# A change to a kernel

A Trainium2 kernel in raw Bass. Each change is traced through the code before it is run; then its result is given, and at the end why.

## The inputs

From the reference program:

~~~python
kernel_name = 'mk_perceiver_d1_seqx_r4_239a18'
~~~

The reference program's inputs, by name, type and shape:

~~~text
x: float32 [16, 64, 1024]
ctx_4096: float32 [16, 1024, 1024]
L0_xattn_x1_scale: float32 [1]
L0_xattn_x1_zp: float32 [1]
L0_xattn_x2_scale: float32 [1]
L0_xattn_x2_zp: float32 [1]
L0_attn_qkv_w: float32 [1024, 3072]
L0_attn_qkv_b: float32 [3072]
L0_attn_out_w: float32 [1024, 1024]
L0_attn_out_b: float32 [1024]
L0_ffn_W: float32 [1024, 1024]
L0_ffn_bias: float32 [1024]
L0_ffn_A: float32 [16, 16, 1024]
L0_ffn_Bf: float32 [16, 1024, 16]
L0_ffn_coeffs: float32 [16]
L0_ffn_scales: float32 [16]
~~~

## The kernel

This version passes the check below. Parts that the changes do not touch are left out, as marked.

~~~python
from contextlib import ExitStack
import numpy as np
import concourse.bass as bass
from concourse import mybir
P = 128
BATCH, SEQ, DM = 16, 64, 1024
CTX = 1024
HEADS, DH = 32, 32
HALF = DH // 2
PAIRS = BATCH // 2
KC = DM // P
NT = 512
RANK = 256
CHUNKS = 2 * CTX // P
GROUPS = 4
HPG = HEADS // GROUPS
EPS = 1e-5
MASK_SEL, MASK_VAL = 51.0, -1304.0
QMAX = 255.0
QMID = 128.0
XSC, WSC, CSC = 64.0, 64.0, 16.0
CODE_BASE = 1024.0
CODE_PAIR = 9.473556003354462e+21
RAW, RING = 2, 6
NEG_RSQRT_MAGIC = 0x5F3759DF - (1 << 22) - (1 << 31)
W_QKV, W_ALL = 24, 32
STATS_LINKS = 11
F32, F16 = mybir.dt.float32, mybir.dt.float16
I32, U8T = mybir.dt.int32, mybir.dt.uint8
ALU = mybir.AluOpType
ACT = mybir.ActivationFunctionType
AX = mybir.AxisListType
C_ID, C_COS, C_SIN, C_SCAL, C_END = 0, 128, 160, 192, 196
H_ID, H_SEL, H_MASK, H_END = 0, 128, 256, 320
def build(nc, x, ctx_in, consts, consts16, scal, qkv_w, out_w, bias_rows, out_bias, ffn_wt, ffn_bias, lora_a, lora_b, lora_w, out):
# ... lines 36 to 38 left out
    x2_dram = nc.dram_tensor("x2_scratch", (PAIRS, P, DM), F32, kind="Internal").ap()
    es = ExitStack()
    with es:
        def sb(name, shape, dt):
            return es.enter_context(nc.sbuf_tensor(name, shape, dt))
        def sem(name):
            return es.enter_context(nc.semaphore(name))
# ... lines 46 to 49 left out
        xa = sb("xa", [P, DM], F32)
# ... lines 51 to 58 left out
        at = sb("at", [P, 5 * DM], F32)
# ... lines 60 to 101 left out
        w32 = wq_l[:, :, :].rearrange("p k n -> p (k n)").bitcast(F32)
        wt = w32[:, 0:8 * DM].rearrange("p (k d) -> p k d", k=KC)
        w16 = wq_h[:, :, :].rearrange("p k n -> p (k n)")
        wf_h = w16[:, 0:8 * DM].rearrange("p (k d) -> p k d", k=KC)
        wf_l = w16[:, 8 * DM:16 * DM].rearrange("p (k d) -> p k d", k=KC)
        fbias = w16[:, 16 * DM:18 * DM].bitcast(F32)
        xs = [w16[:, (18 + 2 * n) * DM:(20 + 2 * n) * DM].bitcast(F32) for n in range(2)]
        wt_early = raw[:, :, :].rearrange("p r (h n) -> p (r h) n", n=NT)
        q1v = q1t[:, :, :, :, :].rearrange("p k b h t -> p (k b h t)")
        spare_code = spare[:, :].bitcast(F16).rearrange("p (h n) -> p h n", h=2)
        la = [[code[:, 2 * j + h, :] for h in range(2)] for j in range(2)]
        lb = [[code[:, 4 + h, :] for h in range(2)], [spare_code[:, h, :] for h in range(2)]]
        lora_stage = [raw[:, 0, :], raw[:, 1, :], q1v.bitcast(F32), lnt[:, :]]
        wt_lnt = lnt[:, :].rearrange("p (u n) -> p u n", u=2)
        yn_h = [xn_h[:, :, :], q1v[:, 0:DM].rearrange("p (k t) -> p k t", k=KC)]
        yn_l = [xn_l[:, :, :], q1v[:, DM:2 * DM].rearrange("p (k t) -> p k t", k=KC)]
        yo = [xa[:, :], outb[:, :]]
        D = [es.enter_context(nc.psum_tensor(f"dense{n}", [P, NT], F32)) for n in range(2)]
        T = [es.enter_context(nc.psum_tensor(f"turn{n}", [P, NT], F32)) for n in range(2)]
        S = [es.enter_context(nc.psum_tensor(f"score{n}", [P, NT], F32)) for n in range(2)]
        XX = es.enter_context(nc.psum_tensor("cross", [P, 2 * NT], F32))
        X = [XX[:, n * NT:(n + 1) * NT] for n in range(2)]
        s_scal = sem("s_scal")
        s_cst = sem("s_cst")
        s_c16 = sem("s_c16")
        s_ones = sem("s_ones")
        s_outb = sem("s_outb")
# ... lines 129 to 156 left out
        s_cp = sem("s_cp")
# ... lines 158 to 180 left out
        s_wt = [sem(f"s_wt{n}") for n in range(5)]
# ... lines 182 to 197 left out
        bias_low_stage = rope[:, 1, :].bitcast(F16)
        def above(value):
            return not isinstance(value, int) or value > 0
        qkt_slot = [0, 2, 1, 3]
        def order(i):
            return (0, 1, 2, 3, 4, 5) if isinstance(i, int) and i == 0 else (0, 2, 1, 3, 4, 5)
        def merge_unit(u):
            return u % KC, slice(u // KC * NT, (u // KC + 1) * NT)
        def wt_unit(u):
            k, cols = merge_unit(u)
            if u < 4:
                return wt_early[:, u, :]
            return wt_lnt[:, u - 4, :] if u < 6 else wt[:, k, cols]
        wt_load = {0: 0, 4: 1, 6: 2, 8: 3, 12: 4}
        def lora_parts(n):
            return la[n] if n < 2 else lb[n - 2]
        def staged(j):
            if j < KC:
                return v_stage[j]
            if j < 2 * KC:
                return o_stage[j - KC]
            if j < W_QKV:
                return value_stage[j - 2 * KC]
            return o_stage[j - W_QKV + 1] if j < W_ALL - 1 else spare_stage
        def chunk0_stage(c):
            return o_stage[c] if c < KC else k_stage[c - KC]
        def chunk1_stage(c):
            if 3 <= c < 7:
                return o_stage[c + 1]
            return slots[c if c < 3 else (c - 7) % 3].rearrange("p (a n) -> p a n", a=2)
        def weight_parts(j):
            kc, col = j % KC, j // KC
            both = wq[:, :, kc, col * DM:(col + 1) * DM] if col < 3 else wo[:, :, kc, :]
            return [both[:, n, :].rearrange("p (a n) -> p a n", a=2) for n in range(2)]
        @block.scalar
        def _(act):
# ... lines 234 to 236 left out
            def bias_high():
                act.wait_ge(s_brow, 48)
                act.activation(bias_t[:, :, :].rearrange("p a n -> p (a n)"), bias_stage, ACT.Copy, scale=WSC).then_inc(s_bhi, 1)
            def weight_hi(j):
                act.wait_ge(s_w[j], 16)
                if 2 * KC <= j < W_QKV:
                    act.wait_ge(s_wlo, j - 2 * KC + 1)
                elif j > W_QKV:
                    act.wait_ge(s_out, 2)
                    act.wait_ge(s_wlo, j)
                act.activation(weight_parts(j)[0], staged(j), ACT.Copy, scale=WSC).then_inc(s_whi, 1)
# ... lines 248 to 266 left out
            def x_high(i, e):
                act.wait_ge(s_xt, 2 * i + e + 1)
                act.activation(xn_h[:, 4 * e:4 * e + 4, :].rearrange("p k t -> p (k t)"), T[e][:, :],
                               ACT.Copy).then_inc(s_xh, 1)
            def a_high(i, e):
                act.wait_ge(s_at, 2 * i + e + 1)
                act.activation(q1t[:, 4 * e:4 * e + 4, :, 0, :],
                               T[e][:, :].rearrange("p (k b t) -> p k b t", k=4, b=2), ACT.Copy).then_inc(s_ah, 1)
            def qk_evac(i, j):
                act.wait_ge(s_qkt, 4 * i + j + 1)
                if j == 0 and not (isinstance(i, int) and i in (0, PAIRS - 1)):
                    act.wait_ge(s_xs, i + 2)
                act.activation(qkt[:, qkt_slot[order(i)[j]], :], T[j % 2][:, :], ACT.Copy).then_inc(s_qke, 1)
            def v_evac(i, n):
                act.wait_ge(s_qkv, 6 * i + 5 + n)
                act.activation(vv[:, n * NT:(n + 1) * NT], D[n][:, :], ACT.Copy, scale=1.0 / (XSC * WSC)).then_inc(s_v, 1)
            def exponent(i, g):
                act.wait_ge(s_sub, 4 * i + g + 1)
                act.activation(pr[:, g % 2, :], pr[:, g % 2, :], ACT.Exp).then_inc(s_exp, 1)
            def p_evac(i, g):
                act.wait_ge(s_pt, 4 * i + g + 1)
                if above(2 * i + g // 2):
                    act.wait_ge(s_pv, 2 * i + g // 2)
                act.activation(pt[:, g % 2, :], T[g % 2][:, :], ACT.Copy).then_inc(s_pte, 1)
            def c_high(i, half):
                act.wait_ge(s_pv, 2 * i + half + 1)
                ms, cols = slice(4 * half, 4 * half + 4), slice(half * NT // 2, (half + 1) * NT // 2)
                for b in range(2):
                    act.activation(c_h[:, ms, b * SEQ:(b + 1) * SEQ], S[b][:, cols].rearrange("p (m t) -> p m t", t=SEQ),
                                   ACT.Copy, scale=CSC).then_inc(s_ch, 1)
            def c_whole(half):
                act.wait_ge(s_pv, half + 1)
                ms, cols = slice(4 * half, 4 * half + 4), slice(half * NT // 2, (half + 1) * NT // 2)
                for b in range(2):
                    act.activation(c_full[:, ms, b * SEQ:(b + 1) * SEQ], S[b][:, cols].rearrange("p (m t) -> p m t", t=SEQ),
                                   ACT.Copy, scale=CSC * WSC).then_inc(s_cl, 1)
            def lora_high(n):
                act.wait_ge(s_lora[n], 16)
                if n == 0:
                    act.wait_ge(s_cmm, CHUNKS * PAIRS)
                if n == 2:
                    act.wait_ge(s_lws, 1)
                act.activation(lora_parts(n)[0], lora_stage[n], ACT.Copy,
                               scale=WSC if n < 2 else lw[:, n - 2, 0:1]).then_inc(s_lhi, 1)
            def merged_high(u):
                k, cols = merge_unit(u)
                if u == 0:
                    act.wait_ge(s_qkv, 6 * PAIRS)
                act.wait_ge(s_wsum, u + 1)
                act.activation(wf_h[:, k, cols], wt_unit(u), ACT.Copy, scale=WSC).then_inc(s_wfh, 1)
            def first_pair():
                def w(*js):
                    for j in js:
                        weight_hi(j)
                def q(*cs):
                    for c in cs:
                        quantise(1, c)
# ... lines 324 to 356 left out
            def next_pair(i, more, late=False):
                def q(*cs):
                    for c in cs:
                        quantise(i + 1, c)
                def w(j):
                    if late:
                        weight_hi(j)
                w(25)
                q(2, 3, 4)
                a_high(i + 1, 0)
                a_high(i + 1, 1)
                w(26)
                q(5, 6)
                w(27)
                qk_evac(i, 0)
                q(7, 8)
                w(28)
                qk_evac(i, 1)
                q(9)
                w(29)
                q(10, 11)
                w(30)
                exponent(i, 0)
                q(12)
                exponent(i, 1)
                q(13)
                qk_evac(i, 2)
                p_evac(i, 0)
                p_evac(i, 1)
                qk_evac(i, 3)
                q(14)
                w(31)
                v_evac(i, 0)
                q(15)
                exponent(i, 2)
                exponent(i, 3)
                c_high(i, 0)
                p_evac(i, 2)
                v_evac(i, 1)
                p_evac(i, 3)
                if more:
                    quantise(i + 2, 0)
                    quantise(i + 2, 1)
                c_high(i, 1)
                x_high(i + 1, 0)
                x_high(i + 1, 1)
            def last_pair(i):
# ... lines 404 to 409 left out
                qk_evac(i, 2)
                p_evac(i, 0)
                p_evac(i, 1)
                qk_evac(i, 3)
                v_evac(i, 0)
                exponent(i, 2)
                exponent(i, 3)
                c_high(i, 0)
                p_evac(i, 2)
                v_evac(i, 1)
                p_evac(i, 3)
                c_high(i, 1)
                for u in range(6):
                    merged_high(u)
            act.wait_ge(s_qc, 1)
            act.wait_ge(s_fill, 1)
            for c in range(4):
                quantise(0, c)
            a_high(0, 0)
            a_high(0, 1)
            bias_high()
            for c in range(4, CHUNKS):
                quantise(0, c)
            a_high(1, 0)
            a_high(1, 1)
# ... lines 435 to 438 left out
            first_pair()
            next_pair(1, True, True)
            with act.Fori(2, PAIRS - 2) as i:
                next_pair(i, True)
            next_pair(PAIRS - 2, False)
            last_pair(PAIRS - 1)
            def y_high(t, s):
                for e in range(2):
                    act.wait_ge(s_yt, 2 * t + e + 1)
                    act.activation(yn_h[s][:, 4 * e:4 * e + 4, :].rearrange("p k t -> p (k t)"), T[e][:, :],
                                   ACT.Copy).then_inc(s_yh, 1)
            y_high(0, 0)
            for u in range(6, 2 * KC):
                merged_high(u)
            y_high(1, 1)
            with act.Fori(1, PAIRS // 2) as j:
                for s in range(2):
                    y_high(2 * j + s, s)
        @block.sync
        def _(sp):
            def load_chunk(i, c):
                if isinstance(i, int) and i == 0:
                    sp.dma_start(chunk0_stage(c), ctx_v[0, c // KC, c % KC, :, :].rearrange("p (a n) -> p a n", a=2)).then_inc(s_ctx0[c], 16)
                    return
                n = c % 3
                if isinstance(i, int) and i == 1:
# ... lines 465 to 472 left out
                    sp.dma_start(chunk1_stage(c), ctx_v[i, c // KC, c % KC, :, :].rearrange("p (a n) -> p a n", a=2)).then_inc(s_ctx0[c], 16)
                    return
                if c == 2:
                    sp.wait_ge(s_xt, 2 * i)
# ... lines 477 to 497 left out
            def store_x2(i):
                sp.wait_ge(s_o, 2 * (i + 1))
                sp.dma_start(x2_dram[i, :, :], xb[:, :]).then_inc(s_st, 16)
# ... lines 501 to 524 left out
            def next_set(i, more):
                for c in range(2, 5):
                    load_chunk(i + 1, c)
                store_x2(i - 1)
                for c in range(5, CHUNKS):
                    load_chunk(i + 1, c)
                if more:
                    load_chunk(i + 2, 0)
                    load_chunk(i + 2, 1)
            with sp.Fori(1, PAIRS - 2) as i:
                next_set(i, True)
            next_set(PAIRS - 2, False)
            sp.wait_ge(s_u8, CHUNKS * PAIRS)
            wt_v = ffn_wt.rearrange("(k p) n -> p k n", p=P)
            def load_wt(n):
                ks = (slice(0, 4), slice(4, 6), slice(6, 8), slice(0, 4), slice(4, 8))[n]
                cols = slice(0, NT) if n < 3 else slice(NT, DM)
                sp.dma_start((wt_early, wt_lnt)[n] if n < 2 else wt[:, ks, cols], wt_v[:, ks, cols]).then_inc(s_wt[n], 16)
            for j in range(2):
                sp.dma_start(lora_stage[j], lora_a[j * P:(j + 1) * P, :]).then_inc(s_lora[j], 16)
            sp.dma_start(lw[:, :, :], lora_w.rearrange("(j p) c -> p j c", p=P)).then_inc(s_lw, 16)
            sp.wait_ge(s_cmm, CHUNKS * PAIRS)
            sp.dma_start(lora_stage[2], lora_b[0:P, :]).then_inc(s_lora[2], 16)
            sp.wait_ge(s_xt, 2 * PAIRS)
            sp.dma_start(lora_stage[3], lora_b[P:2 * P, :]).then_inc(s_lora[3], 16)
            store_x2(PAIRS - 2)
            sp.wait_ge(s_llo, 2)
            load_wt(0)
            sp.wait_ge(s_llo, 4)
            load_wt(1)
            sp.wait_ge(s_qkv, 6 * PAIRS)
            load_wt(2)
            sp.wait_ge(s_st, 32)
            for n in range(2):
                sp.dma_start(xs[n], x2_dram[n, :, :]).then_inc(s_x2[n], 16)
            load_wt(3)
            load_wt(4)
            sp.dma_start(fbias, ffn_bias.rearrange("(a n) -> a n", a=1).to_broadcast([P, DM])).then_inc(s_fb, 16)
            store_x2(PAIRS - 1)
            sp.wait_ge(s_st, 16 * PAIRS)
            def store(t, s):
                for n in range(2):
                    sp.wait_ge(s_res, 2 * t + n + 1)
                    cols = slice(n * NT, (n + 1) * NT)
                    sp.dma_start(out_pair[t, :, cols], yo[s][:, cols]).then_inc(s_end[s], 16)
            with sp.Fori(0, PAIRS // 2 - 1) as j:
                for s in range(2):
                    sp.wait_ge(s_y0, 2 * j + s + 1)
# ... lines 573 to 579 left out
        def _(pool):
            def rows_after_next(i):
                pool.wait_ge(s_sc, 4 * i + 2)
                pool.wait_ge(s_xs, i + 2)
                pool.dma_start(x_early, x_pair[i + 2, :, :]).then_inc(s_x, 16)
# ... lines 585 to 594 left out
            pool.dma_start(outb[:, :], out_bias.rearrange("(a n) -> a n", a=1).to_broadcast([P, DM])).then_inc(s_outb, 16)
            pool.wait_ge(s_cp, 1)
            pool.dma_start(xa[:, :], x_pair[1, :, :]).then_inc(s_x, 16)
            rows_after_next(0)
            with pool.Fori(1, PAIRS - 2) as i:
# ... lines 600 to 602 left out
        def _(dve):
            links = {"base": 0, "n": 0}
            def link(ins):
                links["n"] += 1
                ins.then_inc(s_dv, 1)
                dve.wait_ge(s_dv, links["base"] + links["n"])
# ... lines 609 to 631 left out
            def row_codes(i, src):
                link(dve.tensor_scalar(q8_tile, src, ab[:, 0:1], ab[:, 1:2], ALU.mult, ALU.subtract))
                if above(i):
                    dve.wait_ge(s_at, 2 * i)
                dve.tensor_scalar(d16, q8_tile, QMID, None, ALU.subtract, ALU.add, accum_out=rs1[:, :]).then_inc(s_a, 1)
                dve.wait_ge(s_a, i + 1)
                link(dve.tensor_scalar(rs1[:, :], rs1[:, :], qc[:, 3:4], qc[:, 4:5], ALU.mult, ALU.add))
            def out_base(i):
                if above(16 * i):
                    dve.wait_ge(s_st, 16 * i)
                else:
                    dve.wait_ge(s_outb, 16)
                dve.tensor_tensor(xb[:, :], xa[:, :], outb[:, :], ALU.add).then_inc(s_cp, 1)
            def x_shift(i):
                if isinstance(i, int) and i == 1:
                    dve.wait_ge(s_x, 16)
                    src = xa[:, :]
                else:
                    if above(i):
                        dve.wait_ge(s_cp, i)
                    src = lnt[:, :] if isinstance(i, int) and i == 0 else x_early
                dve.tensor_scalar(xa[:, :], src, rs1[:, :], None, ALU.add).then_inc(s_xs, 1)
                dve.wait_ge(s_xs, i + 1)
            def last_codes():
                c = CHUNKS - 1
                dve.wait_ge(s_ctx0[c], 16)
                dve.wait_ge(s_cmm, c - RING + 1)
                low_bytes = code[:, c % RING, :].bitcast(U8T).rearrange("p (a n b) -> p a n b", a=2, b=2)[:, 1, :, 0]
                dve.tensor_scalar(low_bytes, chunk0_stage(c)[:, 1, :], qc[:, 1:2], z2, ALU.mult, ALU.add).then_inc(s_u8half, 1)
            def norm2(i):
                dve.wait_ge(s_ce, 2 * i + 2)
                mean_rstd(xa[:, :], XSC)
                if isinstance(i, int) and i == 0:
                    dve.tensor_scalar(lnt[:, 0:NT], xa[:, 0:NT], mv[:, 0:1], nw[:, 0:1], ALU.subtract, ALU.mult).then_inc(s_xnhalf, 1)
                    dve.tensor_scalar(lnt[:, NT:DM], xa[:, NT:DM], mv[:, 0:1], nw[:, 0:1], ALU.subtract, ALU.mult).then_inc(s_xn, 1)
                else:
                    dve.tensor_scalar(lnt[:, :], xa[:, :], mv[:, 0:1], nw[:, 0:1], ALU.subtract, ALU.mult).then_inc(s_xn, 1)
            def x_low(i, e):
                dve.wait_ge(s_xh, 2 * i + e + 1)
                dve.tensor_tensor(xn_l[:, 4 * e:4 * e + 4, :].rearrange("p k t -> p (k t)"), T[e][:, :],
                                  xn_h[:, 4 * e:4 * e + 4, :].rearrange("p k t -> p (k t)"), ALU.subtract).then_inc(s_xl, 1)
            def weight_lo(j):
                dve.wait_ge(s_whi, j + 1)
                hi, lo = weight_parts(j)
                dve.scalar_tensor_tensor(lo, staged(j), WSC, hi, ALU.mult, ALU.subtract).then_inc(s_wlo, 1)
            def cross_evac(i, b):
                dve.wait_ge(s_cmm, CHUNKS * i + 8 * (b + 1))
                rows = slice(b * SEQ, (b + 1) * SEQ)
                link(dve.scalar_tensor_tensor(xa[rows, :], XX[0:SEQ, :], qc[0:SEQ, 2:3], xa[rows, :], ALU.mult, ALU.add))
                dve.scalar_tensor_tensor(xa[rows, :], XX[SEQ:P, :], qc[SEQ:P, 2:3], xa[rows, :], ALU.mult, ALU.add).then_inc(s_ce, 1)
            def rotate(i, j):
                dve.wait_ge(s_qkv, 6 * i + j + 1)
                if above(4 * i + j):
                    dve.wait_ge(s_qr, 4 * i + j)
                src = D[j % 2][:, :].rearrange("p (h d) -> p h d", d=DH)
                t1 = rope[:, 0, :].rearrange("p (h d) -> p h d", d=DH)
                t2 = rope[:, 1, :].rearrange("p (h d) -> p h d", d=DH)
                dve.tensor_tensor(t1, src, cosb, ALU.mult)
                dve.tensor_tensor(t2[:, :, 0:HALF], src[:, :, HALF:DH], sin_lo, ALU.mult)
                dve.tensor_tensor(t2[:, :, HALF:DH], src[:, :, 0:HALF], sin_hi, ALU.mult).then_inc(s_rt, 1)
                dve.wait_ge(s_rt, 4 * i + j + 1)
                if above(4 * i + j - 1):
                    dve.wait_ge(s_qkt, 4 * i + j - 1)
                dve.tensor_tensor(rope[:, 2 + j % 2, :], rope[:, 0, :], rope[:, 1, :], ALU.add).then_inc(s_qr, 1)
            def softmax_in(i, g):
                p3 = pr[:, g % 2, :].rearrange("p (h k) -> p h k", k=SEQ)
                s3 = S[g % 2][:, :].rearrange("p (h k) -> p h k", k=SEQ)
                dve.wait_ge(s_sc, 4 * i + g + 1)
                link(dve.tensor_reduce(smx[:, g % 2, :], s3, AX.X, ALU.max))
                if above(4 * i + g - 1):
                    dve.wait_ge(s_pt, 4 * i + g - 1)
                dve.tensor_tensor(p3, s3, smx[:, g % 2, :].unsqueeze(2).to_broadcast([P, HPG, SEQ]),
                                  ALU.subtract).then_inc(s_sub, 1)
            def softmax_out(i, g):
                p3 = pr[:, g % 2, :].rearrange("p (h k) -> p h k", k=SEQ)
                dve.wait_ge(s_exp, 4 * i + g + 1)
                link(dve.tensor_reduce(ssum[:, g % 2, :], p3, AX.X, ALU.add))
                link(dve.reciprocal(ssum[:, g % 2, :], ssum[:, g % 2, :]))
                dve.tensor_tensor(p3, p3, ssum[:, g % 2, :].unsqueeze(2).to_broadcast([P, HPG, SEQ]),
                                  ALU.mult).then_inc(s_p, 1)
            def c_low(i, half):
                ms, cols = slice(4 * half, 4 * half + 4), slice(half * NT // 2, (half + 1) * NT // 2)
                for b in range(2):
                    dve.wait_ge(s_ch, 4 * i + 2 * half + b - 3)
                    tokens = slice(b * SEQ, (b + 1) * SEQ)
                    dve.scalar_tensor_tensor(c_l[:, ms, tokens], S[b][:, cols].rearrange("p (m t) -> p m t", t=SEQ), CSC,
                                             c_h[:, ms, tokens], ALU.mult, ALU.subtract).then_inc(s_cl, 1)
            def out_evac(i, n):
                dve.wait_ge(s_out, 2 * i + n + 1)
                dve.wait_ge(s_cp, i + 1)
                dst = xb[:, n * NT:(n + 1) * NT]
                dve.scalar_tensor_tensor(dst, D[n][:, :], 1.0 / (CSC * WSC), dst, ALU.mult, ALU.add).then_inc(s_o, 1)
            def merged_sum(u):
                dve.wait_ge(s_wf, u + 1)
                if u in wt_load:
                    dve.wait_ge(s_wt[wt_load[u]], 16)
                dve.scalar_tensor_tensor(wt_unit(u), X[u % 2][:, :], 1.0 / (WSC * WSC), wt_unit(u), ALU.mult, ALU.add).then_inc(s_wsum, 1)
            def merged_low(u):
                k, cols = merge_unit(u)
                dve.wait_ge(s_wfh, u + 1)
                dve.scalar_tensor_tensor(wf_l[:, k, cols], wt_unit(u), WSC, wf_h[:, k, cols],
                                         ALU.mult, ALU.subtract).then_inc(s_wfl, 1)
            def merged(*us):
                for u in us:
                    merged_sum(u)
                    if u > 0:
                        merged_low(u - 1)
            def lora_weights():
                dve.wait_ge(s_lw, 16)
                dve.scalar_tensor_tensor(lw[:, :, 0:1], lw[:, :, 0:1], WSC, lw[:, :, 1:2], ALU.mult, ALU.mult).then_inc(s_lws, 1)
                dve.wait_ge(s_lws, 1)
            def lora_low(n):
                dve.wait_ge(s_lhi, n + 1)
                hi, lo = lora_parts(n)
                dve.scalar_tensor_tensor(lo, lora_stage[n], WSC if n < 2 else lw[:, n - 2, 0:1], hi, ALU.mult, ALU.subtract).then_inc(s_llo, 1)
            def first_pair():
                def w(*js):
                    for j in range(*js):
                        weight_lo(j)
# ... lines 751 to 777 left out
            def next_pair(i, more, late=False):
                def w(j):
                    if late:
                        weight_lo(j)
                row_codes(i + 1, x_early)
                w(25)
                rotate(i, 0)
                w(26)
                out_base(i)
                x_shift(i + 1)
                w(27)
                rotate(i, 1)
                w(28)
                w(29)
                softmax_in(i, 0)
                softmax_in(i, 1)
                rotate(i, 2)
                softmax_out(i, 0)
                softmax_out(i, 1)
                w(30)
                rotate(i, 3)
                cross_evac(i + 1, 0)
                if more:
                    row_stats(i + 2, x_early)
                softmax_in(i, 2)
                softmax_in(i, 3)
                w(31)
                softmax_out(i, 2)
                softmax_out(i, 3)
                c_low(i, 0)
                cross_evac(i + 1, 1)
                norm2(i + 1)
                c_low(i, 1)
                x_low(i + 1, 0)
                x_low(i + 1, 1)
                out_evac(i, 0)
                out_evac(i, 1)
            def last_pair(i):
                lora_weights()
                for n in range(4):
                    lora_low(n)
                rotate(i, 0)
                out_base(i)
                rotate(i, 1)
                merged_sum(0)
                merged_sum(1)
                softmax_in(i, 0)
                softmax_in(i, 1)
                rotate(i, 2)
                softmax_out(i, 0)
                softmax_out(i, 1)
                rotate(i, 3)
                merged_sum(2)
                merged_sum(3)
                softmax_in(i, 2)
                softmax_in(i, 3)
                merged_sum(4)
                softmax_out(i, 2)
                softmax_out(i, 3)
                merged_sum(5)
                c_low(i, 0)
                c_low(i, 1)
            link(dve.memset(pick[:, :, :], 0.0))
            for j in range(3):
                dve.memset(pick[32 * j:32 * j + 2, j, :], XSC)
            def bias_low():
                dve.wait_ge(s_bhi, 1)
                dve.scalar_tensor_tensor(bias_low_stage, bias_stage, WSC,
                                         bias_t[:, :, :].rearrange("p a n -> p (a n)"), ALU.mult, ALU.subtract).then_inc(s_bset, 1)
            dve.memset(q1t[:, :, :, 1, :], 1.0).then_inc(s_ones, 1)
            dve.wait_ge(s_scal, 16)
            link(dve.reciprocal(qc[:, 0:1], s1))
            link(dve.reciprocal(qc[:, 1:2], s2))
            link(dve.tensor_tensor(qc[:, 2:3], s1, s2, ALU.mult))
            link(dve.tensor_scalar(qc[:, 3:4], z2, -1.0, -CODE_BASE, ALU.mult, ALU.add))
# ... lines 853 to 872 left out
            def run(i):
                links["base"], links["n"] = start + per_pair * (i - 2), 0
                next_pair(i, True)
                assert links["n"] == per_pair, links["n"]
# ... lines 877 to 883 left out
            last_pair(PAIRS - 1)
            def stats3(s, k):
                dve.wait_ge(s_x2[s], 16 * (k + 1))
                mean_rstd(xs[s], XSC)
            def apply3(t, s):
                if isinstance(t, int) and t == 0:
                    dve.wait_ge(s_xt, 2 * PAIRS)
                    dve.wait_ge(s_wfl, 6)
                else:
                    dve.wait_ge(s_yt, 2 * t)
                dve.tensor_scalar(lnt[:, :], xs[s], mv[:, 0:1], nw[:, 0:1], ALU.subtract, ALU.mult).then_inc(s_n3, 1)
            def residual(t, s, k):
                dve.wait_ge(s_fb, 16)
                dve.wait_ge(s_cp, PAIRS)
                if above(32 * k):
                    dve.wait_ge(s_end[s], 32 * k)
                dve.tensor_tensor(yo[s], xs[s], fbias, ALU.add).then_inc(s_y0, 1)
            def y_low(t, s):
                for e in range(2):
                    dve.wait_ge(s_yh, 2 * t + e + 1)
                    dve.tensor_tensor(yn_l[s][:, 4 * e:4 * e + 4, :].rearrange("p k t -> p (k t)"), T[e][:, :],
                                      yn_h[s][:, 4 * e:4 * e + 4, :].rearrange("p k t -> p (k t)"),
                                      ALU.subtract).then_inc(s_yl, 1)
            def y_evac(t, s, n):
                dve.wait_ge(s_ffn, 2 * t + n + 1)
                if n == 0:
                    dve.wait_ge(s_y0, t + 1)
                cols = slice(n * NT, (n + 1) * NT)
                dve.scalar_tensor_tensor(yo[s][:, cols], D[n][:, :], 1.0 / (XSC * WSC), yo[s][:, cols],
                                         ALU.mult, ALU.add).then_inc(s_res, 1)
            for u in range(4):
                merged_low(u)
            stats3(0, 0)
            merged_low(4)
            merged_low(5)
            apply3(0, 0)
            merged_sum(6)
            merged_sum(7)
            out_evac(PAIRS - 1, 0)
            merged_low(6)
            merged_low(7)
            merged_sum(8)
            y_low(0, 0)
            merged_sum(9)
            merged_low(8)
            out_evac(PAIRS - 1, 1)
            merged(10, 11)
            residual(0, 0, 0)
            merged(12)
            stats3(1, 0)
            merged(13, 14, 15)
            merged_low(2 * KC - 1)
            apply3(1, 1)
            residual(1, 1, 0)
            start2 = links["base"] + links["n"]
            per_two = 2 * STATS_LINKS
            def two(j, last):
                links["base"], links["n"] = start2 + per_two * j, 0
                for s in range(2):
                    t = 2 * j + s
                    y_evac(t, s, 0)
                    if s == 0 or not last:
                        y_low(t + 1, 1 - s)
                    if not last:
                        stats3(s, j + 1)
                        apply3(t + 2, s)
                    y_evac(t, s, 1)
                    if not last:
                        dve.wait_ge(s_res, 2 * t + 2)
                        residual(t + 2, s, j + 1)
                assert last or links["n"] == per_two, links["n"]
# ... lines 955 to 958 left out
        def _(pe):
            def turn(bank, src, e, done):
                for k in range(4):
                    c = (4 * e + k) * P
                    ins = pe.transpose(bank[:, k * P:(k + 1) * P], src[:, c:c + P], ident)
                ins.then_inc(done, 1)
            def dense(bank, a_h, a_l, w_h, w_l, col, started, done, between={}, due=None, last=None):
                for k in range(KC):
                    if due:
                        due(k)
                    w_hi, w_lo = w_h[:, k, col:col + NT], w_l[:, k, col:col + NT]
                    pe.matmul(bank[:, :], a_h[:, k, :], w_hi, start=(k == 0 and not started), stop=False)
                    pe.matmul(bank[:, :], a_h[:, k, :], w_lo, start=False, stop=False)
                    ins = pe.matmul(bank[:, :], a_l[:, k, :], w_hi, start=False, stop=(k == KC - 1 and not last))
                    if k == KC - 1:
                        if last:
                            last()
                        else:
                            ins.then_inc(done, 1)
                    for step in between.get(k, ()):
                        step()
            def bias(n, begins):
                rows = slice(32 * (n % 3), 32 * (n % 3) + 32)
                return pe.matmul(D[begins][:, :], pick[rows, n % 3, 0:1].to_broadcast([32, P]), bias_t[rows, n // 3, :],
                                 start=bool(begins), stop=not begins)
            def first_bias(b, n):
                pe.matmul(D[b][:, :], pick[:, n % 3, 0:1].to_broadcast([P, P]), bias_t[:, n // 3, :], start=True, stop=False)
            def two_biases(i, j):
                bias(order(i)[j], 0).then_inc(s_qkv, 1)
                bias(order(i)[j + 1], 1)
# ... lines 989 to 1004 left out
            def a_turn(i, e):
                for k in range(4):
                    c = (4 * e + k) * P
                    ins = pe.matmul(T[e][:, k * P:(k + 1) * P], d16[:, c:c + P], ident16, start=True, stop=True)
                ins.then_inc(s_at, 1)
            def qk_turn(i, j):
                pe.wait_ge(s_qr, 4 * i + j + 1)
                turn(T[j % 2], rope[:, 2 + j % 2, :], 0, s_qkt)
            def tiles_due(start):
                return lambda n: pe.wait_ge(s_wlo, start + n + 1)
            def qkv(i, j, between={}, due=None):
                n = order(i)[j]
                if j == 0 and above(2 * i - 1):
                    pe.wait_ge(s_o, 2 * i - 1)
                elif j in (2, 4):
                    pe.wait_ge(s_rt, 4 * i + j - 1)
                def both_biases():
                    if j == 0:
                        if above(2 * i):
                            pe.wait_ge(s_o, 2 * i)
                    else:
                        pe.wait_ge(s_rt, 4 * i + j)
                    two_biases(i, j)
                dense(D[j % 2], xn_h, xn_l, wq_h, wq_l, n * NT, j % 2 == 1, s_qkv, between, due, both_biases if j % 2 == 0 else None)
            def next_codes(i):
                pe.wait_ge(s_a, i + 1)
                for e in range(2):
                    a_turn(i, e)
            def scores(i, half):
                done = 3 + half if isinstance(i, int) and i == 0 else 2 * half + 2
                pe.wait_ge(s_qke, 4 * i + done)
# ... lines 1036 to 1042 left out
                for m in range(4):
                    for b in range(2):
                        c, col = m * P + b * SEQ, (2 * m + b) * SEQ
                        for g in range(GROUPS):
# ... lines 1047 to 1050 left out
                            if m == 3 and b == 1 and par:
                                ins.then_inc(s_sc, 1)
            def p_turn(i, g):
                pe.wait_ge(s_p, 4 * i + g + 1)
                turn(T[g % 2], pr[:, g % 2, :], 0, s_pt)
            def values_due(i, half):
                pe.wait_ge(s_v, 2 * i + half + 1)
                pe.wait_ge(s_pte, 4 * i + 2 * half + 2)
                if half:
                    pe.wait_ge(s_cl, 4 * i + 2)
                else:
                    pe.wait_ge(s_sub, 4 * i + 4)
            def values(i, half):
                for m in range(4 * half, 4 * half + 4):
                    for b in range(2):
# ... lines 1066 to 1070 left out
                ins.then_inc(s_pv, 1)
            def project(i, n, half, between={}):
                if half == 0:
                    pe.wait_ge(s_v, 2 * i + n + 1)
                if n == 0:
                    pe.wait_ge(s_cl, 4 * i + 2 * half + 2)
                    if isinstance(i, int) and i == 1:
                        pe.wait_ge(s_wlo, W_QKV + 4 * half + 4)
                cols = slice(n * NT, (n + 1) * NT)
                for k in range(4 * half, 4 * half + 4):
                    pe.matmul(D[n][:, :], c_h[:, k, :], wo_h[:, k, cols], start=(k == 0), stop=False)
                    pe.matmul(D[n][:, :], c_h[:, k, :], wo_l[:, k, cols], start=False, stop=False)
                    ins = pe.matmul(D[n][:, :], c_l[:, k, :], wo_h[:, k, cols], start=False, stop=(k == KC - 1))
                    if k == KC - 1:
                        ins.then_inc(s_out, 1)
                    for step in between.get(k, ()):
                        step()
            def project_whole(n, half, between={}):
                if half == 0:
                    pe.wait_ge(s_v, n + 1)
# ... lines 1091 to 1100 left out
            def x_turn(i, first=False):
                if first:
                    pe.wait_ge(s_xnhalf, 1)
                else:
                    pe.wait_ge(s_xn, i + 1)
                for e in range(2):
                    if first:
                        pe.wait_ge(s_ah, 4)
                        if e:
                            pe.wait_ge(s_xn, 1)
                    else:
                        pe.wait_ge(s_pte, 4 * i - 1 + e)
                    turn(T[e], lnt, e, s_xt)
            def merge(u):
                k, cols = merge_unit(u)
                if u == 0:
                    pe.wait_ge(s_llo, 4)
                    pe.wait_ge(s_ce, 2 * PAIRS)
                if u >= 2:
                    pe.wait_ge(s_wsum, u - 1)
                rank_rows = slice(k * P, (k + 1) * P)
                for j in range(2):
                    pe.matmul(X[u % 2][:, :], la[j][0][:, rank_rows], lb[j][0][:, cols], start=(j == 0), stop=False)
                    pe.matmul(X[u % 2][:, :], la[j][0][:, rank_rows], lb[j][1][:, cols], start=False, stop=False)
                    ins = pe.matmul(X[u % 2][:, :], la[j][1][:, rank_rows], lb[j][0][:, cols], start=False, stop=(j == 1))
                ins.then_inc(s_wf, 1)
            def y_turn(t):
                pe.wait_ge(s_n3, t + 1)
                for e in range(2):
                    if isinstance(t, int) and t == 0:
                        pe.wait_ge(s_pte, 4 * PAIRS)
                    else:
                        pe.wait_ge(s_yl, 2 * t - 1 + e)
                    turn(T[e], lnt, e, s_yt)
            def at(step, *args):
                return lambda: step(*args)
            def turned(i, j):
                pe.wait_ge(s_qke, 4 * i + j + 1)
            def evacuated(i, g):
                pe.wait_ge(s_pte, 4 * i + g + 1)
            def started(j):
                if j > 1:
                    pe.wait_ge(s_rt, j - 1)
                first_bias(j % 2, order(0)[j])
            def high(j, ks, rows, due=None, between={}):
                n = order(0)[j]
                for k in ks:
                    if due:
                        due(k)
                    for a in rows:
                        pe.matmul(D[j % 2][:, :], a[:, k, :], wq_h[:, k, n * NT:(n + 1) * NT], start=False, stop=False)
                    for step in between.get(k, ()):
                        step()
            def low(j, due=None, between={}):
                n = order(0)[j]
                for k in range(KC):
# ... lines 1157 to 1163 left out
            def high_due(start):
                return lambda k: pe.wait_ge(s_whi, start + k + 1)
            def first_pair():
                def c(*cs):
                    for n in cs:
                        chunk(1, n)
                def rows_high(k):
                    if k % 4 == 0:
                        pe.wait_ge(s_xh, k // 4 + 1)
                    pe.wait_ge(s_whi, k + 1)
                def rows_low(k):
                    pe.wait_ge(s_xl, k // 4 + 1)
# ... lines 1176 to 1188 left out
                started(4)
                high(4, range(KC), both, high_due(2 * KC), {3: [at(turned, 0, 0), at(qk_turn, 0, 2)], 6: [at(c, 0)], 7: [at(turned, 0, 1), at(qk_turn, 0, 3)]})
                started(5)
                high(5, range(KC), both, None, {1: [at(c, 1)], 2: [at(scores, 0, 0)], 4: [at(c, 2)], 5: [at(c, 3)], 7: [at(c, 4)]})
                low(4, tiles_due(2 * KC), {2: [at(c, 5)], 4: [at(scores, 0, 1)], 5: [at(c, 6)]})
                low(5, None, {0: [at(turned, 0, 2), at(p_turn, 0, 0)], 3: [at(c, 7)], 5: [at(p_turn, 0, 1)]})
                values_due(0, 0)
                values(0, 0)
                project_whole(0, 0, {1: [at(c, 8)], 2: [at(c, 9), at(evacuated, 0, 0), at(p_turn, 0, 2)], 3: [at(c, 10), at(evacuated, 0, 1), at(p_turn, 0, 3)]})
                project_whole(1, 0, {0: [at(c, 11)], 1: [at(c, 12)], 2: [at(c, 13), at(values_due, 0, 1)], 3: [at(values, 0, 1), at(c, 14)]})
                c(15)
                project_whole(0, 1, {7: [at(x_turn, 1)]})
                project_whole(1, 1)
            def next_pair(i, ahead):
                def c(*cs):
                    for n in cs:
                        if ahead:
                            chunk(i + 1, n)
                def m(u):
                    if not ahead:
                        merge(u)
                def codes_turned(e):
                    if ahead:
                        pe.wait_ge(s_ah, 2 * i + 3 + e)
                pe.wait_ge(s_xl, 2 * i + 2)
                qkv(i, 0, {5: [at(next_codes, i + 1)]} if ahead else {})
                qkv(i, 1, {0: [at(c, 0)], 2: [at(c, 1)], 4: [at(codes_turned, 0), at(qk_turn, i, 0)], 5: [at(c, 2), at(m, 0)], 7: [at(c, 3)]})
                qkv(i, 2, {1: [at(c, 4)], 3: [at(codes_turned, 1), at(qk_turn, i, 1)], 4: [at(c, 5), at(m, 1)], 6: [at(scores, i, 0)], 7: [at(c, 6)]})
                qkv(i, 3, {1: [at(c, 7)], 2: [at(m, 2)], 5: [at(turned, i, 0), at(qk_turn, i, 2)], 6: [at(turned, i, 2), at(p_turn, i, 0)], 7: [at(p_turn, i, 1)]})
                qkv(i, 4, {1: [at(m, 3)], 4: [at(evacuated, i, 1), at(qk_turn, i, 3)], 6: [at(c, 8)], 7: [at(c, 9)]})
                qkv(i, 5, {0: [at(scores, i, 1)], 1: [at(c, 10, 11), at(m, 4)], 2: [at(c, 12, 13), at(m, 5)], 3: [at(c, 14, 15), at(values_due, i, 0)], 4: [at(values, i, 0)],
                           6: [at(evacuated, i, 0), at(p_turn, i, 2)], 7: [at(p_turn, i, 3)]})
                project(i, 0, 0, {2: [at(values_due, i, 1)], 3: [at(values, i, 1)]})
                project(i, 1, 0)
                if ahead:
                    x_turn(i + 1)
                else:
                    merge(6)
                    merge(7)
                project(i, 0, 1)
                project(i, 1, 1)
            pe.wait_ge(s_c16, 16)
            next_codes(0)
            pe.wait_ge(s_ones, 1)
            for n in range(CHUNKS):
                chunk(0, n)
            pe.wait_ge(s_ah, 2)
            next_codes(1)
            pe.wait_ge(s_cst, 16)
            pe.wait_ge(s_blo, 48)
            started(0)
            started(1)
            x_turn(0, first=True)
            first_pair()
            next_pair(1, True)
            with pe.Fori(2, PAIRS - 1) as i:
                next_pair(i, True)
            next_pair(PAIRS - 1, False)
            y_turn(0)
            for u in range(8, 12):
                merge(u)
            def ffn(t, s, n, first=False):
                if n == 0:
                    pe.wait_ge(s_yl, 2 * t + 2)
                if first:
                    pe.wait_ge(s_o, 2 * PAIRS - 1 + n)
                    pe.wait_ge(s_wfl, KC * (n + 1))
                else:
                    pe.wait_ge(s_res, 2 * t - 1 + n)
                between = {k: [at(merge, 12 + k)] for k in range(4)} if first and n == 0 else {}
                if first and n == 1:
                    between = {4: [at(y_turn, 1)]}
                dense(D[n], yn_h[s], yn_l[s], wf_h, wf_l, n * NT, False, s_ffn, between)
            def two(j, first, last):
                for s in range(2):
                    t = 2 * j + s
                    ffn(t, s, 0, first and s == 0)
                    if (s == 0 or not last) and not (first and s == 0):
                        y_turn(t + 1)
                    ffn(t, s, 1, first and s == 0)
            two(0, True, False)
            with pe.Fori(1, PAIRS // 2 - 1) as j:
                two(j, False, False)
            two(PAIRS // 2 - 1, False, True)
def _constants():
    t = np.arange(P) % SEQ
    inv = (1.0 / (np.float32(10000.0) ** (np.arange(HALF, dtype=np.float32) / np.float32(HALF)))).astype(np.float32)
    ang = t.astype(np.float32)[:, None] * inv[None, :]
    scale = np.float32(DH ** -0.25 / (XSC * WSC))
    cos, sin = np.cos(ang).astype(np.float32) * scale, np.sin(ang).astype(np.float32) * scale
    return np.concatenate([np.eye(P, dtype=np.float32), cos, cos, -sin, sin], axis=1)
def _constants16():
    t = np.arange(P)
    hidden = np.arange(SEQ)[None, :] > (t % SEQ)[:, None]
    mask = np.where(hidden, MASK_VAL, 0.0)
    row_of = np.where(t[:, None] % SEQ == t[None, :] % SEQ, MASK_SEL, 0.0)
    return np.concatenate([np.eye(P), row_of, mask], axis=1).astype(np.float16)
def kernel(**inputs):
# ... lines 1287 to 1309 left out
    args = [nc.dram_tensor(f"in_{k}", v.shape, mybir.dt.from_np(v.dtype), kind="ExternalInput").ap()
            for k, v in arrays.items()]
    result = nc.dram_tensor("result", (BATCH, SEQ, DM), F32, kind="ExternalOutput").ap()
# ... lines 1313 to 1316 left out
~~~

## The check

Each version is built for the chip and then run in the instruction-level simulator with its race detector on. The run must end, and the outputs must be finite and agree with the reference within bounds. A version can fail by a data race, a semaphore race, a deadlock, NaN or inf, wrong values, a read of memory that it has not written, or a refusal by the build. The simulator fills memory that was never written with NaN and refuses most reads of bytes that still belong to an earlier tile.

## Change 1, to the kernel above

~~~diff
--- before.py
+++ after.py
@@ -113,6 +113,8 @@
         lb = [[code[:, 4 + h, :] for h in range(2)], [spare_code[:, h, :] for h in range(2)]]
         lora_stage = [raw[:, 0, :], raw[:, 1, :], q1v.bitcast(F32), lnt[:, :]]
         wt_lnt = lnt[:, :].rearrange("p (u n) -> p u n", u=2)
+        wt_xa = xa[:, :].rearrange("p (u n) -> p u n", u=2)
+        wt_q1t = q1v.bitcast(F32).rearrange("p (u n) -> p u n", u=2)
         yn_h = [xn_h[:, :, :], q1v[:, 0:DM].rearrange("p (k t) -> p k t", k=KC)]
         yn_l = [xn_l[:, :, :], q1v[:, DM:2 * DM].rearrange("p (k t) -> p k t", k=KC)]
         yo = [xa[:, :], outb[:, :]]
@@ -207,8 +209,10 @@
             k, cols = merge_unit(u)
             if u < 4:
                 return wt_early[:, u, :]
-            return wt_lnt[:, u - 4, :] if u < 6 else wt[:, k, cols]
-        wt_load = {0: 0, 4: 1, 6: 2, 8: 3, 12: 4}
+            if u < 10:
+                return (wt_lnt, wt_xa, wt_q1t)[(u - 4) // 2][:, u % 2, :]
+            return wt[:, k, cols]
+        wt_load = {0: 0, 4: 1, 6: 2, 8: 3, 10: 4}
         def lora_parts(n):
             return la[n] if n < 2 else lb[n - 2]
         def staged(j):
@@ -419,7 +423,7 @@
                 v_evac(i, 1)
                 p_evac(i, 3)
                 c_high(i, 1)
-                for u in range(6):
+                for u in range(10):
                     merged_high(u)
             act.wait_ge(s_qc, 1)
             act.wait_ge(s_fill, 1)
@@ -448,7 +452,7 @@
                     act.activation(yn_h[s][:, 4 * e:4 * e + 4, :].rearrange("p k t -> p (k t)"), T[e][:, :],
                                    ACT.Copy).then_inc(s_yh, 1)
             y_high(0, 0)
-            for u in range(6, 2 * KC):
+            for u in range(10, 2 * KC):
                 merged_high(u)
             y_high(1, 1)
             with act.Fori(1, PAIRS // 2) as j:
@@ -537,9 +541,9 @@
             sp.wait_ge(s_u8, CHUNKS * PAIRS)
             wt_v = ffn_wt.rearrange("(k p) n -> p k n", p=P)
             def load_wt(n):
-                ks = (slice(0, 4), slice(4, 6), slice(6, 8), slice(0, 4), slice(4, 8))[n]
+                ks = (slice(0, 4), slice(4, 6), slice(6, 8), slice(0, 2), slice(2, 8))[n]
                 cols = slice(0, NT) if n < 3 else slice(NT, DM)
-                sp.dma_start((wt_early, wt_lnt)[n] if n < 2 else wt[:, ks, cols], wt_v[:, ks, cols]).then_inc(s_wt[n], 16)
+                sp.dma_start((wt_early, wt_lnt, wt_xa, wt_q1t)[n] if n < 4 else wt[:, ks, cols], wt_v[:, ks, cols]).then_inc(s_wt[n], 16)
             for j in range(2):
                 sp.dma_start(lora_stage[j], lora_a[j * P:(j + 1) * P, :]).then_inc(s_lora[j], 16)
             sp.dma_start(lw[:, :, :], lora_w.rearrange("(j p) c -> p j c", p=P)).then_inc(s_lw, 16)
@@ -552,12 +556,13 @@
             load_wt(0)
             sp.wait_ge(s_llo, 4)
             load_wt(1)
+            load_wt(3)
+            sp.wait_ge(s_cp, PAIRS)
+            load_wt(2)
             sp.wait_ge(s_qkv, 6 * PAIRS)
-            load_wt(2)
             sp.wait_ge(s_st, 32)
             for n in range(2):
                 sp.dma_start(xs[n], x2_dram[n, :, :]).then_inc(s_x2[n], 16)
-            load_wt(3)
             load_wt(4)
             sp.dma_start(fbias, ffn_bias.rearrange("(a n) -> a n", a=1).to_broadcast([P, DM])).then_inc(s_fb, 16)
             store_x2(PAIRS - 1)
@@ -824,19 +829,23 @@
                 softmax_in(i, 0)
                 softmax_in(i, 1)
                 rotate(i, 2)
+                merged_sum(2)
                 softmax_out(i, 0)
                 softmax_out(i, 1)
                 rotate(i, 3)
-                merged_sum(2)
                 merged_sum(3)
+                merged_sum(4)
+                merged_sum(5)
                 softmax_in(i, 2)
                 softmax_in(i, 3)
-                merged_sum(4)
+                merged_sum(6)
                 softmax_out(i, 2)
                 softmax_out(i, 3)
-                merged_sum(5)
+                merged_sum(7)
                 c_low(i, 0)
+                merged_sum(8)
                 c_low(i, 1)
+                merged_sum(9)
             link(dve.memset(pick[:, :, :], 0.0))
             for j in range(3):
                 dve.memset(pick[32 * j:32 * j + 2, j, :], XSC)
@@ -917,23 +926,24 @@
             merged_low(4)
             merged_low(5)
             apply3(0, 0)
-            merged_sum(6)
-            merged_sum(7)
+            merged_low(6)
             out_evac(PAIRS - 1, 0)
-            merged_low(6)
             merged_low(7)
-            merged_sum(8)
+            merged_low(8)
+            merged_low(9)
+            merged_sum(10)
             y_low(0, 0)
-            merged_sum(9)
-            merged_low(8)
+            merged_sum(11)
+            merged_low(10)
             out_evac(PAIRS - 1, 1)
-            merged(10, 11)
+            merged(12)
+            merged(13)
+            merged(14)
+            merged(15)
+            merged_low(2 * KC - 1)
+            stats3(1, 0)
+            apply3(1, 1)
             residual(0, 0, 0)
-            merged(12)
-            stats3(1, 0)
-            merged(13, 14, 15)
-            merged_low(2 * KC - 1)
-            apply3(1, 1)
             residual(1, 1, 0)
             start2 = links["base"] + links["n"]
             per_two = 2 * STATS_LINKS
@@ -1212,19 +1222,18 @@
                         pe.wait_ge(s_ah, 2 * i + 3 + e)
                 pe.wait_ge(s_xl, 2 * i + 2)
                 qkv(i, 0, {5: [at(next_codes, i + 1)]} if ahead else {})
-                qkv(i, 1, {0: [at(c, 0)], 2: [at(c, 1)], 4: [at(codes_turned, 0), at(qk_turn, i, 0)], 5: [at(c, 2), at(m, 0)], 7: [at(c, 3)]})
-                qkv(i, 2, {1: [at(c, 4)], 3: [at(codes_turned, 1), at(qk_turn, i, 1)], 4: [at(c, 5), at(m, 1)], 6: [at(scores, i, 0)], 7: [at(c, 6)]})
+                qkv(i, 1, {0: [at(c, 0)], 2: [at(c, 1)], 4: [at(codes_turned, 0), at(qk_turn, i, 0)], 5: [at(c, 2), at(m, 0)], 7: [at(c, 3), at(m, 1)]})
+                qkv(i, 2, {1: [at(c, 4)], 3: [at(codes_turned, 1), at(qk_turn, i, 1)], 4: [at(c, 5)], 6: [at(scores, i, 0)], 7: [at(c, 6)]})
                 qkv(i, 3, {1: [at(c, 7)], 2: [at(m, 2)], 5: [at(turned, i, 0), at(qk_turn, i, 2)], 6: [at(turned, i, 2), at(p_turn, i, 0)], 7: [at(p_turn, i, 1)]})
-                qkv(i, 4, {1: [at(m, 3)], 4: [at(evacuated, i, 1), at(qk_turn, i, 3)], 6: [at(c, 8)], 7: [at(c, 9)]})
-                qkv(i, 5, {0: [at(scores, i, 1)], 1: [at(c, 10, 11), at(m, 4)], 2: [at(c, 12, 13), at(m, 5)], 3: [at(c, 14, 15), at(values_due, i, 0)], 4: [at(values, i, 0)],
-                           6: [at(evacuated, i, 0), at(p_turn, i, 2)], 7: [at(p_turn, i, 3)]})
-                project(i, 0, 0, {2: [at(values_due, i, 1)], 3: [at(values, i, 1)]})
+                qkv(i, 4, {0: [at(m, 3)], 3: [at(m, 4)], 4: [at(evacuated, i, 1), at(qk_turn, i, 3)], 6: [at(c, 8), at(m, 5)], 7: [at(c, 9)]})
+                qkv(i, 5, {0: [at(scores, i, 1)], 1: [at(c, 10, 11)], 2: [at(c, 12, 13), at(m, 6)], 3: [at(c, 14, 15), at(values_due, i, 0)], 4: [at(values, i, 0)],
+                           5: [at(m, 7)], 6: [at(evacuated, i, 0), at(p_turn, i, 2)], 7: [at(p_turn, i, 3)]})
+                project(i, 0, 0, {0: [at(m, 8)], 2: [at(values_due, i, 1)], 3: [at(values, i, 1)]})
                 project(i, 1, 0)
                 if ahead:
                     x_turn(i + 1)
                 else:
-                    merge(6)
-                    merge(7)
+                    merge(9)
                 project(i, 0, 1)
                 project(i, 1, 1)
             pe.wait_ge(s_c16, 16)
@@ -1245,7 +1254,7 @@
                 next_pair(i, True)
             next_pair(PAIRS - 1, False)
             y_turn(0)
-            for u in range(8, 12):
+            for u in range(10, 12):
                 merge(u)
             def ffn(t, s, n, first=False):
                 if n == 0:
@@ -1257,7 +1266,7 @@
                     pe.wait_ge(s_res, 2 * t - 1 + n)
                 between = {k: [at(merge, 12 + k)] for k in range(4)} if first and n == 0 else {}
                 if first and n == 1:
-                    between = {4: [at(y_turn, 1)]}
+                    between = {7: [at(y_turn, 1)]}
                 dense(D[n], yn_h[s], yn_l[s], wf_h, wf_l, n * NT, False, s_ffn, between)
             def two(j, first, last):
                 for s in range(2):
~~~

### Trace

1. The diff, in order.
- Views: `wt_xa` (xa as 2×512 F32) and `wt_q1t` (q1v as 2×512 F32). `wt_unit` sends u=6,7 to xa, u=8,9 to q1t, and u≥10 to `wt`. `wt_load` changes to {0:0, 4:1, 6:2, 8:3, 10:4}.
- ACT: `merged_high` 0..9 in `last_pair`, then 10..15 after `y_high(0, 0)`.
- SP: loads 3 and 4 are resliced. Load 3 follows load 1, load 2 follows `s_cp >= PAIRS`, and load 4 follows `s_qkv`.
- DVE: ten `merged_sum` calls in `last_pair`; the tail is reordered.
- PE: merges 0..9 are placed inside `next_pair(7, False)`, 10 and 11 after `y_turn(0)`, and 12..15 stay in the first ffn. `y_turn(1)` moves from k=4 to k=7.

2. Shapes and mapping. q1v is a p (k b h t) flattening with a DM half for each of `yn_h[1]` and `yn_l[1]`, so it holds 2048 fp16, which is 1024 F32 or 2×512. xa is 1024 F32.
- Load 2 brings k 6..7, columns 0:512: units 6 and 7. `(6-4)//2` = 1 selects wt_xa, with slots 0 and 1.
- Load 3 brings k 0..1, columns 512:1024: units 8 and 9, index 2, wt_q1t.
- Load 4 brings k 2..7: units 10..15, first waited for at u=10.
Every unit has a writer under its own name and a wait before its first use.

3. Does load 3 overwrite live q1t bytes? `lora_stage[2]` also lives there. Its own load came after `s_cmm >= 128`, so the cross matmuls that could read q1t are finished. Load 3 follows `sp.wait_ge(s_llo, 4)`; the third `s_llo` comes from `lora_low(2)`, which itself waited for ACT's `s_lhi`. Both readers are done.

4. Does load 2 overwrite live xa? The last use in the pairs is `out_base(7)`, `xa + outb`, whose increment makes `s_cp` 8. `norm2(7)`, `x_shift(7)` and `cross_evac(7, ·)` precede it on DVE, a strict FIFO. x_turn reads lnt, not xa. `out_base(7)` waits for `s_st` 112, that is stores 0..6; `store_x2(PAIRS - 2)` stands before `load_wt(0)` on SP. So SP's new wait makes no cycle, and it orders the write.

5. Loads into weight memory. `wt` lies in wq_l and `xs` in wq_h; load 4 and both xs loads remain behind `s_qkv >= 48`. Loads 2 and 3 no longer touch wq_l, so standing before that wait is harmless.

6. Can the last pair (i=7) lock up? PE: m0 at qkv 1 k5 needs `s_llo` 4 and `s_ce` 16; DVE does the four `lora_low` calls first. m1 at k7 comes after the matmul that raises `s_qkv` to 44, so rotate 1 can run and then sums 0 and 1.
qkv 2 needs `s_rt` 29 and 30, both from rotates 0 and 1. Scores(7,0) precede softmax_in 0 and 1. Its bias at k7 raises `s_qkv` to 45 for rotate 2.

7. DVE's sum 2 now precedes softmax_out 0. m2 is at qkv 3 k2 and needs only `s_wsum` 1. It stands before the k6 `p_turn`, which needs softmax_out 0. No cycle. Rotate 3 needs `s_qkv` 46, raised before the k7 step `p_turn(7, 1)`.

8. Sums 3, 4 and 5 now precede softmax_in 2.
- qkv 4 starts on `s_rt` 31 (rotate 2). m3 at k0 needs `s_wsum` 2; m4 at k3 needs 3, from sum 2.
- At k4, `evacuated(7, 1)` needs ACT's p_evac 1, fed by p_turn 1, and `qk_turn` 3 needs rotate 3. All are ahead of sum 3 on DVE.
- m5 at k6 needs `s_wsum` 4 from sum 3. Sum 5 then has its `s_wf` 6.
Scores(7,1) at qkv 5 k0 need qk_evac 3, which needs nothing from sum 5.

9. Second half.
- m6 at k2 needs `s_wsum` 5 and comes before `values_due`. The latter needs `s_sub` 32, from softmax_in 3, which precedes sum 6.
- m7 at k5 needs 6, from sum 5; p_turn 2 at k6 needs softmax_out 2, after sum 6. m7 stands before p_turn 3, so sum 7 is met.
- `project(7, 0, 0)` needs `s_cl` 30, from `c_low(7, 0)`, before sum 8; m8 at its k0 needs `s_wsum` 7, from sum 6.
- `c_low(7, 1)` needs values(7,1) through ACT, at project k3. `merge(9)` needs 8, from sum 7. `project(7, 0, 1)` then needs `s_cl` 32, before sum 9.
Each wait points backward. The seven left-out lines at 404 to 409 and in scores/values are not guessed at; their printed neighbours keep their order.

10. PSUM. Even merges use X[0], odd ones X[1]. `merge(u)` waits for `s_wsum` u-1, meaning sum u-2 has read that bank. m0 is behind all `cross_evac` through `s_ce` 16. Each group starts with start=True at j=0 in a bank of its own, while dense uses D; the open D group is in another bank, so the has_written clear, which the Trainium skill's PSUM page limits to one bank, does not hit it.

11. Tail. `merged_high(0)` waits for `s_qkv` 48, and lows follow `s_wfh`. DVE's lows run 0..5, apply3, 6, then out_evac, 7, 8, 9, each needing ACT's highs 0..9, which need sums already done. ACT next waits in `y_high(0, 0)` for `y_turn(0)`, satisfied by apply3(0,0).
Sum 10 needs `merge(10)`, which PE issues after `y_turn(0)` on `s_wsum` 9. `y_low(0, 0)` needs y_high; low 10 needs high 10, placed after y_high on ACT. `merge(11)` needs `s_wsum` 10, ready.

12. First ffn, n=0: needs `s_yl` 2, `s_o` 15, `s_wfl` 8, all before `merged(12)` on DVE. Merges 12..15 need `s_wsum` 11..14, and sums 12..15 follow one by one. Lows run in order 0..15, with `merged(12)` doing low 11, so `s_wfl` 8 and 16 name the right halves. n=1 needs `s_wfl` 16 and `s_o` 16. `y_turn(1)` needs `s_n3` 2 from apply3(1,1), placed after low 15 with no dependence on ffn n=1 or on the residual.

13. Reuse of the new homes. `residual(0, 0, 0)` writes xa; ACT's highs 6 and 7 were waited for by lows 6 and 7, and those are earlier on DVE. SP's load 2 was waited for at sum 6. `y_high(1, 1)` writes q1v: it needs `y_turn(1)`, which PE issues after `s_wfl` 16, so low 9 has finished reading. The `yn_l[1]` write comes later still. lnt: apply3(1,1) waits for `s_yt` 2, so `y_turn(0)` has read it.

14. Moved residual: does anything need `s_y0` 1 sooner? Only `y_evac(0, 0, 0)` and SP's reload of `xs[0]` do, both later. Link numbers before `start2` are unchanged.

15. Loop bodies: with ahead=True `m` does nothing, and `c` keeps its order at every key, so pairs 1..6 keep their stream. Project's key 0 lies in its k range 0..3.

16. Weighing. No fault was found. The riskiest new access is load 2 into xa, closed by `sp.wait_ge(s_cp, PAIRS)`; next is the reuse of q1t by `y_high(1, 1)`, closed by ffn's `s_wfl` wait of 16. The forecast is a pass, with the residual risk in left-out lines.

Verdict before the run: it passes the check (chance of passing: 90 in 100).

### Result

The version passed the check. It also gave the right result on a Trainium2 chip.

## Why change 1 passed

A near version deadlocked:

~~~text
DeadlockException: Deadlock detected!
simulate(): machine quiescent with 37 timeline(s) still parked — deadlock:
  core 0 I-1131: parked on SemWait { wait: SyncWait { sync_type: semaphore, id: 198, ant_name: Some("s_o"), wait_mode: sem_ge_imm, wait_value: Some(16), wait_reg: None }, receive_overhead_ns: 0 }
  core 0 I-2331: parked on SemWait { wait: SyncWait { sync_type: semaphore, id: 214, ant_name: Some("s_wf"), wait_mode: sem_ge_imm, wait_value: Some(9), wait_reg: None }, receive_overhead_ns: 11 }
[cut]
~~~

From that version to this one:

~~~diff
--- before.py
+++ after.py
@@ -843,8 +843,8 @@
                 softmax_out(i, 3)
                 merged_sum(7)
+                c_low(i, 0)
                 merged_sum(8)
-                c_low(i, 0)
+                c_low(i, 1)
                 merged_sum(9)
-                c_low(i, 1)
             link(dve.memset(pick[:, :, :], 0.0))
             for j in range(3):
~~~

The tightest place is the tail of `last_pair(7)` on DVE. In this version `c_low(i, 0)` stands before `merged_sum(8)`. PE issues merge 8 at key 0 inside `project(i, 0, 0, {0: [at(m, 8)], ...})`, and that call first executes `pe.wait_ge(s_cl, 4 * i + 2 * half + 2)`, which is 30 for pair 7. Seven earlier pairs give 28; `c_low(7, 0)` adds the two increments still needed. Merge 8 then gives `s_wf` 9, and sum 8 proceeds.

The near version put `merged_sum(8)` ahead of `c_low(i, 0)`. DVE waited for `s_wf` 9, which only merge 8 supplies, while PE waited for `s_cl` 30, which only the queued `c_low` supplies. The message prints the DVE side, `s_wf` with `wait_value: Some(9)`. The PE side is not in the printed part. The `s_o` wait for 16 is likely SP's `store_x2(PAIRS - 1)`, downstream of the stall.

The other swapped pair is not the cause by the code: merge 9 precedes `project(i, 0, 1)` and needs only `s_wsum` 8, so sum 9 ahead of `c_low(i, 1)` would be met (not run alone). The rule comes from the code: each engine's stream stops at its wait, so an increment queued behind it cannot release it.

The trace in hindsight. The forecast was right. Step 9 decided it: `s_cl` 30 comes from `c_low(7, 0)`, "before sum 8", and m8 needs `s_wsum` 7 from sum 6. That is exactly the order the near version broke. Step 16 ranks load 2 into xa as the riskiest access and does not single out this order.

One false detail, in step 9: "seven left-out lines at 404 to 409"; that span holds six lines. The recounted semaphore values in steps 6 to 12 agree with the code.

Steps 8 and 9 rest partly on left-out lines of `scores`, `values` and the ACT part of `last_pair`. The simulator pass settles that those hide no deadlock or detected race in this version; the chip run adds a right result on trn2.

To carry over. When work on one engine is interleaved into another's stream, check for each moved wait that its producer does not sit behind a wait of its own whose increment is queued after the moved one; here, the `s_cl` wait at the entry of `project` guards merge 8.
